# Order of row loads and result stores on the sync queue in the sorted-expert pair loop of layer 0

A Trainium2 kernel in raw Bass, reviewed for correctness before it was run.

## The reference

~~~python
import numpy as np
import jax
import jax.numpy as jnp
def _softmax(x, axis=-1):
    return jax.nn.softmax(x, axis=axis)
def _gelu(x):
    return jax.nn.gelu(x, approximate=True)
def _silu(x):
    return jax.nn.silu(x)
def _sigmoid(x):
    return jax.nn.sigmoid(x)
def _layernorm(x, axis=-1, eps=1e-05):
    m = jnp.mean(x, axis=axis, keepdims=True)
    v = jnp.var(x, axis=axis, keepdims=True)
    return (x - m) / jnp.sqrt(v + eps)
def _scatter_add(tgt, idx, src, axis=0):
    return tgt.at[idx].add(src)
def _segment_sum(src, seg, n):
    return jax.ops.segment_sum(src, seg, n)
kernel_name = 'mk_prb_d2_jaxref_r8_318fe0'
def setup_inputs(seed: int=0):
    np.random.seed(seed)
    _w = jnp.asarray
    def _L0_attn_setup():
        import jax, jax.numpy as jnp
        import numpy as np
        HEADS = 4
        DIM_HEAD = 32
        EPS = 1e-05
        key = jax.random.key(seed)
        ks = jax.random.split(key, 6)
        b, n, dim = (8, 512, 128)
        hidden = HEADS * DIM_HEAD
        x = jax.random.normal(ks[0], (b, n, dim), dtype=jnp.float32)
        gamma = jnp.ones((1, 1, dim), dtype=jnp.float32)
        beta = jnp.zeros((1, 1, dim), dtype=jnp.float32)
        w_qkv = jax.random.normal(ks[1], (dim, hidden * 3), dtype=jnp.float32) / np.sqrt(dim)
        w_out = jax.random.normal(ks[2], (hidden, dim), dtype=jnp.float32) / np.sqrt(hidden)
        b_out = jnp.zeros((dim,), dtype=jnp.float32)
        return {'x': x, 'gamma': gamma, 'beta': beta, 'w_qkv': w_qkv, 'w_out': w_out, 'b_out': b_out}
    _L0_attn_in = _L0_attn_setup()
    def _L0_ffn_setup():
        import jax, jax.numpy as jnp
        import numpy as np
        DIM = 128
        HIDDEN = 256
        N_EXPERTS = 8
        TOP_K = 2
        EPS = 1e-06
        def rms_norm(x, scale, eps=EPS):
            ms = jnp.mean(jnp.square(x.astype(jnp.float32)), axis=-1, keepdims=True)
            s = scale.astype(jnp.float32) * jax.lax.rsqrt(ms + eps)
            return x * s.astype(x.dtype)
        def moe_linear(xf, ids, W):
            E = W.shape[0]
            out = jnp.zeros((xf.shape[0], W.shape[1]), dtype=xf.dtype)
            for e in range(E):
                out = out + jnp.where((ids == e)[:, None], xf @ W[e].T, 0.0)
            return out
        key = jax.random.key(seed)
        k1, k2, k3, k4 = jax.random.split(key, 4)
        x = jax.random.normal(k1, (4, 512, DIM), dtype=jnp.float32)
        norm_scale = jnp.ones((DIM,), dtype=jnp.float32)
        w_router = jax.random.normal(k2, (N_EXPERTS, DIM), dtype=jnp.float32) / np.sqrt(DIM)
        lim_up = np.sqrt(6.0 / (DIM + 2 * HIDDEN))
        w_up = jax.random.uniform(k3, (N_EXPERTS, 2 * HIDDEN, DIM), dtype=jnp.float32, minval=-lim_up, maxval=lim_up)
        lim_dn = np.sqrt(6.0 / (HIDDEN + DIM))
        w_down = jax.random.uniform(k4, (N_EXPERTS, DIM, HIDDEN), dtype=jnp.float32, minval=-lim_dn, maxval=lim_dn)
        return {'x': x, 'norm_scale': norm_scale, 'w_router': w_router, 'w_up': w_up, 'w_down': w_down}
    _L0_ffn_in = _L0_ffn_setup()
    def _L1_attn_setup():
        import math
        import jax, jax.numpy as jnp
        import numpy as np
        HEADS = 16
        DIM_HEAD = 64
        NUM_NULL_KV = 2
        ATTN_SCALE = 8.0
        LN_EPS = 1e-05
        def _alibi_slopes(heads):
            start = 2.0 ** (-2.0 ** (-(math.log2(heads) - 3.0)))
            return np.array([start * start ** i for i in range(heads)], dtype=np.float32)
        def _l2norm(t):
            return t / jnp.maximum(jnp.linalg.norm(t, axis=-1, keepdims=True), 1e-12)
        key = jax.random.key(seed)
        ks = jax.random.split(key, 5)
        b, n, dim = (4, 256, 128)
        return {'x': jax.random.normal(ks[0], (b, n, dim), dtype=jnp.float32), 'gamma': jnp.ones((dim,), dtype=jnp.float32), 'w_q': jax.random.normal(ks[1], (dim, HEADS * DIM_HEAD), dtype=jnp.float32) * 0.02, 'w_kv': jax.random.normal(ks[2], (dim, 2 * HEADS * DIM_HEAD), dtype=jnp.float32) * 0.02, 'null_kv': jax.random.normal(ks[3], (HEADS, 2 * NUM_NULL_KV, DIM_HEAD), dtype=jnp.float32), 'q_scale': jnp.ones((DIM_HEAD,), dtype=jnp.float32), 'k_scale': jnp.ones((DIM_HEAD,), dtype=jnp.float32), 'w_out': jax.random.normal(ks[4], (HEADS * DIM_HEAD, dim), dtype=jnp.float32) * 0.02}
    _L1_attn_in = _L1_attn_setup()
    def _L1_ffn_setup():
        import jax, jax.numpy as jnp
        import numpy as np
        N_EXPERTS = 8
        N_GROUP = 4
        TOPK_GROUP = 2
        TOP_K = 2
        HIDDEN = 128
        INTER = 256
        B, S = (1, 128)
        def _grouped_topk(scores):
            T, E = scores.shape
            per_group = E // N_GROUP
            group_scores = scores.reshape(T, N_GROUP, per_group).max(-1)
            _, gidx = jax.lax.top_k(group_scores, TOPK_GROUP)
            gmask = jnp.zeros((T, N_GROUP), scores.dtype).at[jnp.arange(T)[:, None], gidx].set(1.0)
            smask = jnp.repeat(gmask, per_group, axis=1)
            masked = jnp.where(smask > 0, scores, 0.0)
            topk_w, topk_ids = jax.lax.top_k(masked, TOP_K)
            topk_w = topk_w / topk_w.sum(-1, keepdims=True)
            return (topk_ids, topk_w)
        key = jax.random.key(seed)
        k1, k2, k3, k4 = jax.random.split(key, 4)
        return {'hidden_states': jax.random.normal(k1, (B, S, HIDDEN), jnp.float32), 'gate_w': jax.random.normal(k2, (N_EXPERTS, HIDDEN), jnp.float32) * 0.02, 'w13_weight': jax.random.normal(k3, (N_EXPERTS, 2 * INTER, HIDDEN), jnp.float32) * 0.02, 'w2_weight': jax.random.normal(k4, (N_EXPERTS, HIDDEN, INTER), jnp.float32) * 0.02}
    _L1_ffn_in = _L1_ffn_setup()
    _d = {'L0_attn_x': _L0_attn_in['x'], 'L0_attn_gamma': _L0_attn_in['gamma'], 'L0_attn_beta': _L0_attn_in['beta'], 'L0_attn_w_qkv': _L0_attn_in['w_qkv'], 'L0_attn_w_out': _L0_attn_in['w_out'], 'L0_attn_b_out': _L0_attn_in['b_out'], 'L0_ffn_norm_scale': _L0_ffn_in['norm_scale'], 'L0_ffn_w_router': _L0_ffn_in['w_router'], 'L0_ffn_w_up': _L0_ffn_in['w_up'], 'L0_ffn_w_down': _L0_ffn_in['w_down'], 'L1_attn_gamma': _L1_attn_in['gamma'], 'L1_attn_w_q': _L1_attn_in['w_q'], 'L1_attn_w_kv': _L1_attn_in['w_kv'], 'L1_attn_null_kv': _L1_attn_in['null_kv'], 'L1_attn_q_scale': _L1_attn_in['q_scale'], 'L1_attn_k_scale': _L1_attn_in['k_scale'], 'L1_attn_w_out': _L1_attn_in['w_out'], 'L1_ffn_gate_w': _L1_ffn_in['gate_w'], 'L1_ffn_w13_weight': _L1_ffn_in['w13_weight'], 'L1_ffn_w2_weight': _L1_ffn_in['w2_weight']}
    _x0 = _d['L0_attn_x']
    _d['L0_attn_x'] = jax.random.normal(jax.random.fold_in(jax.random.key(seed), 1), (8, 256, 128), dtype=_x0.dtype)
    del _x0
    return _d
def reference(L0_attn_x, L0_attn_gamma, L0_attn_beta, L0_attn_w_qkv, L0_attn_w_out, L0_attn_b_out, L0_ffn_norm_scale, L0_ffn_w_router, L0_ffn_w_up, L0_ffn_w_down, L1_attn_gamma, L1_attn_w_q, L1_attn_w_kv, L1_attn_null_kv, L1_attn_q_scale, L1_attn_k_scale, L1_attn_w_out, L1_ffn_gate_w, L1_ffn_w13_weight, L1_ffn_w2_weight):
    def _L0_attn_ref(x, gamma, beta, w_qkv, w_out, b_out):
        import jax, jax.numpy as jnp
        import numpy as np
        HEADS = 4
        DIM_HEAD = 32
        EPS = 1e-05
        b, n, dim = x.shape
        mean = jnp.mean(x, axis=2, keepdims=True)
        var = jnp.var(x, axis=2, keepdims=True)
        xn = (x - mean) / jnp.sqrt(var + EPS) * gamma + beta
        qkv = jnp.einsum('bnc,ck->bnk', xn, w_qkv)
        q, k, v = jnp.split(qkv, 3, axis=2)
        def to_heads(t):
            return t.reshape(b, n, HEADS, DIM_HEAD)
        q, k, v = (to_heads(q), to_heads(k), to_heads(v))
        q = q * DIM_HEAD ** (-0.5)
        k = jax.nn.softmax(k, axis=1)
        context = jnp.einsum('bnhd,bnhe->bhde', k, v)
        out = jnp.einsum('bhde,bnhd->bnhe', context, q)
        out = out.reshape(b, n, HEADS * DIM_HEAD)
        out = jnp.einsum('bnk,kc->bnc', out, w_out) + b_out
        return out + x
    def _L0_ffn_ref(x, norm_scale, w_router, w_up, w_down):
        import jax, jax.numpy as jnp
        import numpy as np
        DIM = 128
        HIDDEN = 256
        N_EXPERTS = 8
        TOP_K = 2
        EPS = 1e-06
        def rms_norm(x, scale, eps=EPS):
            ms = jnp.mean(jnp.square(x.astype(jnp.float32)), axis=-1, keepdims=True)
            s = scale.astype(jnp.float32) * jax.lax.rsqrt(ms + eps)
            return x * s.astype(x.dtype)
        def moe_linear(xf, ids, W):
            E = W.shape[0]
            out = jnp.zeros((xf.shape[0], W.shape[1]), dtype=xf.dtype)
            for e in range(E):
                out = out + jnp.where((ids == e)[:, None], xf @ W[e].T, 0.0)
            return out
        B, S, D = x.shape
        skip = x
        xn = rms_norm(x, norm_scale)
        scores = (xn @ w_router.T).astype(jnp.float32)
        scores_topk, idx = jax.lax.top_k(scores, TOP_K)
        weights = jax.nn.softmax(scores_topk, axis=-1)
        xf = jnp.broadcast_to(xn[..., None, :], (B, S, TOP_K, D)).reshape(-1, D)
        ids = idx.reshape(-1)
        up = moe_linear(xf, ids, w_up)
        u, gate = jnp.split(up, 2, axis=-1)
        h = u * jax.nn.silu(gate)
        down = moe_linear(h, ids, w_down)
        down = down.reshape(B, S, TOP_K, D)
        out = jnp.sum(down * weights[..., None].astype(down.dtype), axis=-2)
        return out + skip
    def _L1_attn_ref(x, gamma, w_q, w_kv, null_kv, q_scale, k_scale, w_out):
        import math
        import jax, jax.numpy as jnp
        import numpy as np
        HEADS = 16
        DIM_HEAD = 64
        NUM_NULL_KV = 2
        ATTN_SCALE = 8.0
        LN_EPS = 1e-05
        def _alibi_slopes(heads):
            start = 2.0 ** (-2.0 ** (-(math.log2(heads) - 3.0)))
            return np.array([start * start ** i for i in range(heads)], dtype=np.float32)
        def _l2norm(t):
            return t / jnp.maximum(jnp.linalg.norm(t, axis=-1, keepdims=True), 1e-12)
        b, n, dim = x.shape
        mu = jnp.mean(x, axis=-1, keepdims=True)
        var = jnp.mean(jnp.square(x - mu), axis=-1, keepdims=True)
        xn = (x - mu) * jax.lax.rsqrt(var + LN_EPS) * gamma
        q = (xn @ w_q).reshape(b, n, HEADS, DIM_HEAD).transpose(0, 2, 1, 3)
        kv = xn @ w_kv
        k, v = jnp.split(kv, 2, axis=-1)
        k = k.reshape(b, n, HEADS, DIM_HEAD).transpose(0, 2, 1, 3)
        v = v.reshape(b, n, HEADS, DIM_HEAD).transpose(0, 2, 1, 3)
        nkv = null_kv.reshape(HEADS, NUM_NULL_KV, 2, DIM_HEAD)
        nk = jnp.broadcast_to(nkv[:, :, 0][None], (b, HEADS, NUM_NULL_KV, DIM_HEAD))
        nv = jnp.broadcast_to(nkv[:, :, 1][None], (b, HEADS, NUM_NULL_KV, DIM_HEAD))
        k = jnp.concatenate([nk, k], axis=2)
        v = jnp.concatenate([nv, v], axis=2)
        q = _l2norm(q) * q_scale
        k = _l2norm(k) * k_scale
        sim = jnp.einsum('bhid,bhjd->bhij', q, k) * ATTN_SCALE
        j = n + NUM_NULL_KV
        rows = jnp.arange(n)
        cols = jnp.arange(j)
        dist = -jnp.abs(cols[None, :] - (rows[:, None] + NUM_NULL_KV)).astype(sim.dtype)
        slopes = jnp.asarray(_alibi_slopes(HEADS))
        sim = sim + dist[None, None] * slopes[None, :, None, None]
        causal_mask = cols[None, :] > rows[:, None] + NUM_NULL_KV
        neg = -jnp.finfo(sim.dtype).max
        sim = jnp.where(causal_mask[None, None], neg, sim)
        attn = jax.nn.softmax(sim, axis=-1)
        out = jnp.einsum('bhij,bhjd->bhid', attn, v)
        out = out.transpose(0, 2, 1, 3).reshape(b, n, HEADS * DIM_HEAD)
        return out @ w_out
    def _L1_ffn_ref(hidden_states, gate_w, w13_weight, w2_weight):
        import jax, jax.numpy as jnp
        import numpy as np
        N_EXPERTS = 8
        N_GROUP = 4
        TOPK_GROUP = 2
        TOP_K = 2
        HIDDEN = 128
        INTER = 256
        B, S = (1, 128)
        def _grouped_topk(scores):
            T, E = scores.shape
            per_group = E // N_GROUP
            group_scores = scores.reshape(T, N_GROUP, per_group).max(-1)
            _, gidx = jax.lax.top_k(group_scores, TOPK_GROUP)
            gmask = jnp.zeros((T, N_GROUP), scores.dtype).at[jnp.arange(T)[:, None], gidx].set(1.0)
            smask = jnp.repeat(gmask, per_group, axis=1)
            masked = jnp.where(smask > 0, scores, 0.0)
            topk_w, topk_ids = jax.lax.top_k(masked, TOP_K)
            topk_w = topk_w / topk_w.sum(-1, keepdims=True)
            return (topk_ids, topk_w)
        Bm, Sm, H = hidden_states.shape
        x = hidden_states.reshape(-1, H)
        T = x.shape[0]
        scores = jax.nn.softmax(x @ gate_w.T, axis=-1)
        topk_ids, topk_w = _grouped_topk(scores)
        combine = jnp.zeros((T, N_EXPERTS), x.dtype).at[jnp.arange(T)[:, None], topk_ids].add(topk_w)
        gu = jnp.einsum('th,eih->tei', x, w13_weight)
        gate, up = (gu[..., :INTER], gu[..., INTER:])
        act = jax.nn.silu(gate) * up
        act = act * combine[:, :, None]
        out = jnp.einsum('tei,ehi->th', act, w2_weight)
        return out.reshape(Bm, Sm, H)
    x = L0_attn_x
    xn = _layernorm(x, axis=-1)
    x = x + _L0_attn_ref(xn, L0_attn_gamma, L0_attn_beta, L0_attn_w_qkv, L0_attn_w_out, L0_attn_b_out) + _L0_ffn_ref(xn, L0_ffn_norm_scale, L0_ffn_w_router, L0_ffn_w_up, L0_ffn_w_down)
    xn = _layernorm(x, axis=-1)
    x = x + _L1_attn_ref(xn, L1_attn_gamma, L1_attn_w_q, L1_attn_w_kv, L1_attn_null_kv, L1_attn_q_scale, L1_attn_k_scale, L1_attn_w_out) + _L1_ffn_ref(xn, L1_ffn_gate_w, L1_ffn_w13_weight, L1_ffn_w2_weight)
    return x
_drawn_inputs = setup_inputs
def setup_inputs(seed=0):
    import zlib
    import numpy as np
    out = dict(_drawn_inputs(seed))
    spreads = {'L0_attn_gamma': (1.0, 0.6),
     'L0_attn_beta': (0.0, 0.1),
     'L0_attn_b_out': (0.0, 0.1),
     'L0_ffn_norm_scale': (1.0, 0.567),
     'L1_attn_gamma': (1.0, 0.6),
     'L1_attn_q_scale': (1.0, 0.6),
     'L1_attn_k_scale': (1.0, 0.6)}
    factors = {'L1_attn_w_q': 3.581,
     'L1_attn_w_kv': 2.904,
     'L1_attn_null_kv': 3.992,
     'L1_ffn_gate_w': 8.0,
     'L1_ffn_w13_weight': 8.0,
     'L1_ffn_w2_weight': 8.0}
    for name, (base, spread) in spreads.items():
        noise = np.random.default_rng([zlib.crc32(name.encode()), seed]).standard_normal(out[name].shape)
        drawn = base * np.exp(spread * noise) if base else spread * noise
        out[name] = jnp.asarray(drawn.astype(out[name].dtype))
    for name, factor in factors.items():
        out[name] = (out[name] * factor).astype(out[name].dtype)
    return out
~~~

## The kernel before

This version deadlocked:

~~~text
DeadlockException: Deadlock detected!
simulate(): machine quiescent with 5 timeline(s) still parked — deadlock:
  core 0 I-1638: parked on SemWait { wait: SyncWait { sync_type: semaphore, id: 180, ant_name: Some("pairpe_turn"), wait_mode: sem_ge_imm, wait_value: Some(5), wait_reg: None }, receive_overhead_ns: 4 }
  core 0 I-318: parked on SemWait { wait: SyncWait { sync_type: semaphore, id: 163, ant_name: Some("rows_stored"), wait_mode: sem_ge_imm, wait_value: Some(320), wait_reg: None }, receive_overhead_ns: 8 }
  core 0 I-3976: parked on SemWait { wait: SyncWait { sync_type: semaphore, id: 184, ant_name: Some("pairact_xh"), wait_mode: sem_ge_imm, wait_value: Some(5), wait_reg: None }, receive_overhead_ns: 11 }
  core 0 I-7820: parked on SemWait { wait: SyncWait { sync_type: semaphore, id: 159, ant_name: Some("rows_loaded0"), wait_mode: sem_ge_imm, wait_value: Some(32), wait_reg: None }, receive_overhead_ns: 12 }
  core 0 I-85: parked on SemWait { wait: SyncWait { sync_type: semaphore, id: 187, ant_name: Some("pairact_out"), wait_mode: sem_ge_imm, wait_value: Some(1), wait_reg: None }, receive_overhead_ns: 0 }
  Core 0: PE waits for SP, SP waits for ACT, ACT waits for PE.
  Core 0: PE is stuck at I-7820 (EventSemaphore, just before kernel.py:1112): rows_loaded0 (Sem159) is 16 and must be >= 32. SP I-87 (DMACopy, kernel.py:358) would add 16, but comes 1 instruction after I-85, where SP is stuck; 3 more instructions would add to it.
[cut]
~~~

Parts that the change does not touch are left out, as marked.

~~~python
from contextlib import ExitStack
import numpy as np
import concourse.bass as bass
from concourse import mybir
F32 = mybir.dt.float32
F32R = mybir.dt.float32r
U32 = mybir.dt.uint32
ALU = mybir.AluOpType
ACT = mybir.ActivationFunctionType
AX = mybir.AxisListType
P = 128
B, S, D = 8, 256, 128
T = S // P
TILES = B * T
E = 8
HID = 256
HB = HID // P
H0, DH0 = 4, 32
H1, DH1 = 16, 64
HD1 = H1 * DH1
HP = H1 // 2
NULL = 2
KEYS = NULL + S
SIM_SCALE = 8.0
GROUPS = 4
LN_EPS, RMS_EPS = 1e-5, 1e-6
HALF = 8
STEPS = T * HP
ROUND = STEPS + 6
PIECES = 2 * ROUND
NULL_PARTS = (0, 32, 64)
NULL_ROWS = 96
FAR = 1e38
FMAX = float(np.finfo(np.float32).max)
PAIRS = (2 * TILES + E) // 2
SLOTS = 2 * PAIRS
ROWS = SLOTS * P
EXPERT_AT = [2, 4, 6, 8, 10, 12, 14, 16]
RING = 6
# ... lines 40 to 61 left out
def build(nc, x, w_small, w_up0, w_dn0, w_qk1, w_v1, w_out1, w_up1, w_dn1, null_k, null_v, consts, distance, out):
    ctx = ExitStack()
    with ctx:
        def sb(name, shape, dt=F32):
            return ctx.enter_context(nc.sbuf_tensor(name, shape, dt))
        def sem(name):
            return ctx.enter_context(nc.semaphore(name))
        def progress(name, names):
            return Progress(sem(name), names)
        sorted_rows = nc.dram_tensor("sorted_rows", (ROWS, D), F32, kind="Internal").ap()
        expert_rows = nc.dram_tensor("expert_rows", (ROWS, D), F32, kind="Internal").ap()
# ... lines 73 to 164 left out
        one = sb("one", [P, 2, T, E])
        cw = sb("cw", [P, T, E])
        qk = sb("qk", [P, 2, T, HD1])
        sq = tin[:].rearrange("p t d -> p (t d)")
        ss = sb("ss", [P, 2, T, H1])
        rn = sb("rn", [P, 2, T, H1])
        qkT = sb("qkT", [P, HP * (S + KEYS)])
        qT = qkT[:, 0:HP * S].rearrange("p (h n) -> p h n", h=HP)
        kT = qkT[:, HP * S:].rearrange("p (h n) -> p h n", h=HP)
        v = sb("v", [P, T, HD1])
        th = [sb(f"th{i}", [P, HB * S]) for i in range(2)]
        mneg = sb("mneg", [P, T, H1])
        lsum = sb("lsum", [P, T, H1])
        rl = sb("rl", [P, T, H1])
        prb = [sb(f"prb{i}", [P, 2, KEYS]) for i in range(2)]
        prT = [sb(f"prT{i}", [P, 2, S]) for i in range(3)]
        pn3 = sb("pn3", [P, NULL_ROWS], F32R)
        pnT = sb("pnT", [NULL_ROWS, P], F32R)
        oT = sb("oT", [P, 4, P])
        x_all = qk[:, 0].rearrange("p t n -> p (t n)").rearrange("p (i d) -> p i d", d=D)
        z_all = qk[:, 1].rearrange("p t n -> p (t n)").rearrange("p (i d) -> p i d", d=D)
        used_z = qk[:, 1].rearrange("p t n -> p (t n)")
        keT = [used_z[:, i * S:(i + 1) * S] for i in range(3)]
        ctxT = [used_z[:, 3 * S + i * P:3 * S + (i + 1) * P] for i in range(2)]
        vk = [used_z[:, 4 * S + i * 512:4 * S + (i + 1) * 512].rearrange("p (a t c) -> p a t c", a=2, t=T) for i in range(2)]
        zT = qkT[:, 0:B * S].rearrange("p (b n) -> p b n", b=B)
        xaT_all = qkT[:, B * S:2 * B * S].rearrange("p (b n) -> p b n", b=B)
        zeros = v[:].rearrange("p t n -> p (t n)")
        dist = prb[0][:, 0]
        nk_sq = prT[0][0:NULL * H1, 0, 0:2 * DH1].rearrange("p (a d) -> p a d", a=2)
        def flat(t):
            return t[:].rearrange("p e n -> p (e n)")
        QUARTER = E * 2 * HID // 4
        def quarter(t, c):
            return flat(t)[:, c * QUARTER:(c + 1) * QUARTER]
        def raw_up(layer, c):
            if layer == 0:
                return bias[:].rearrange("p h n -> p (h n)")[:, c * QUARTER:(c + 1) * QUARTER]
            return (flat(xf_all) if c < 2 else moe_buf)[:, c % 2 * QUARTER:(c % 2 + 1) * QUARTER]
        def two_banks(name):
            return ctx.enter_context(nc.psum_tensor(name, [P, 1024], F32))
        b_upA, b_upB, b_rest, b_last = two_banks("b_upA"), two_banks("b_upB"), two_banks("b_rest"), two_banks("b_last")
        b_gate, b_up = b_upA[:, 0:512], b_upA[:, 512:1024]
        b_sim = [b_upB[:, 0:512], b_upB[:, 512:1024]]
        b_prT, b_y = b_rest[:, 0:512], b_rest[:, 512:1024]
        b_pv, b_front = b_last[:, 0:512], b_last[:, 512:1024]
        turn_ring = [b_gate, b_up, *b_sim]
        mix_ring = [*turn_ring, b_pv, b_front]
        b_logit, b_count = b_y, b_prT
        pair_up = [b_upA, b_upB]
        pair_T = [b_pv, b_front]
        b_hidT, b_rows = b_prT, b_y
        def proj_bank(b, n):
            return turn_banks[n % 3] if b == 0 else b_front
        turn_banks = [b_front, *b_sim]
        def turn_bank(name):
            return turn_banks[TURNS.index(name) % 3]
        x_in = [sem(f"x_in{g}") for g in range(B)]
        small_in, const_in, up0_in, dn0_in = (sem(n) for n in ("small_in", "const_in", "up0_in", "dn0_in"))
        wqk_in, wv_in, wout_in, dn1_in, null_in, dist_in = (sem(n) for n in ("wqk_in", "wv_in", "wout_in", "dn1_in", "null_in", "dist_in"))
        up1_in = [sem(f"up1_in{i}") for i in range(2)]
        half_set, warm_set = sem("half_set"), sem("warm_set")
        pad_set = sem("pad_set")
        bias_set = sem("bias_set")
        qscale_set = sem("qscale_set")
        up_hi, up_lo = [sem(f"up_hi{i}") for i in range(2)], [sem(f"up_lo{i}") for i in range(2)]
        wqk_hi, wqk_lo = sem("wqk_hi"), sem("wqk_lo")
        null_dve, null_pool, null_pe = sem("null_dve"), sem("null_pool"), sem("null_pe")
        nv_in, nv_zero, nv_high, nv_set = (sem(n) for n in ("nv_in", "nv_zero", "nv_high", "nv_set"))
        zero_set, zero_in = sem("zero_set"), sem("zero_in")
        row_stats, row_aggr, row_var, row_sd, row_r = (sem(n) for n in ("row_stats", "row_aggr", "row_var", "row_sd", "row_r"))
        z_set, z_turned, zT_set, xaT_set, logit_set, router0_set = (
            sem(n) for n in ("z_set", "z_turned", "zT_set", "xaT_set", "logit_set", "router0_set"))
        xf_set, keep_set, acc_set = sem("xf_set"), sem("keep_set"), sem("acc_set")
        routed, counted = sem("routed"), sem("counted")
        gap_exp = sem("gap_exp")
        scattered = sem("scattered")
        kT_null = sem("kT_null")
        rows_loaded = [sem(f"rows_loaded{i}") for i in range(4)]
        rows_stored = sem("rows_stored")
        rows_taken = [sem(f"rows_taken{i}") for i in range(2)]
        out_stored = sem("out_stored")
        QKT = [f"qkT{n}" for n in range(8)]
        PROJ = [f"proj{n}" for n in range(8)]
        TURNS = QKT[:4] + [x for n in range(4) for x in (f"qkT{n + 4}", f"v{n}")]
        SS = lambda n: [f"ss{n}", f"floor{n}"]
        LN = lambda r: [f"stats{r}", f"aggr{r}"]
        mix_pe = {n: sem(f"mixpe_{n}") for n in ("qk", "vk", "ctx", "mix", "out")}
        mix_act = {n: sem(f"mixact_{n}") for n in ("kexp", "vk", "mix")}
        mix_dve = {n: sem(f"mixdve_{n}") for n in ("nkmax", "rksum", "qsT", "ctxT", "add")}
        pair_pe = {n: sem(f"pairpe_{n}") for n in ("turn", "up", "hidT", "down")}
        pair_act = {n: sem(f"pairact_{n}") for n in ("xh", "th", "hidT", "out")}
        pair_dve = {n: sem(f"pairdve_{n}") for n in ("xl", "ga", "hid")}
        pe_f1 = progress("pe_f1", ["T1", "logit1"] + PROJ + TURNS)
        act_f1 = progress("act_f1", ["xaT1", "xfT1", "xa_h", "rexp0", "rexp1"] + [x for n in range(8) for x in (f"proj{n}", f"sq{n}")] + TURNS + ["xfh1"])
        pool_f1 = progress("pool_f1", ["var0", "rstd0", "var1", "rstd1"] + [f"rn{n}" for n in range(8)] + ["xfl1"])
        unit = progress("unit", [f"nrm{n}" for n in range(8)])
        dve_f1 = progress("dve_f1", ["first", "x1"] + LN(0) + ["xn1"] + LN(1) + ["tin1", "xa_l", "rt1", "nrmax"]
                          + [x for n in range(8) for x in SS(n)]
                          + ["rsum", "prob", "group", "gmax", "gidx", "gidxf", "gone", "gmask", "masked", "max", "idx", "idxf"]
                          + ["den1", "rden", "rdenh", "tw1", "one1", "cw1"])
        pe_moe = progress("pe_moe", moe_order(["g"], ["dn"], ["u"]))
        act_moe = progress("act_moe", moe_order(["th"], []))
        dve_moe = progress("dve_moe", moe_order(["ga"], ["y"], ["hid"]))
        def piece_of(n):
            return n // 4, n // 2 % 2, n % 2
        def unit_vectors(engine, n):
            w, t, g = piece_of(n)
            part = qk[:, w, t, g * 512:g * 512 + 512].rearrange("p (h d) -> p h d", h=HALF)
            norms = rn[:, w, t, g * HALF:(g + 1) * HALF]
            engine.tensor_tensor(part, part, norms.unsqueeze(2).to_broadcast([P, HALF, DH1]), ALU.mult)\
                .then_inc(*unit(f"nrm{n}"))
        def expert_before(b, e):
            return (b, e - 1) if e else (b - 1, E - 1)
        def head_order(per_step):
            return [n for p in range(ROUND) for n in per_step(p)]
        def halves_at(p, late):
            return [(p - late) // 4] if p >= late and (p - late) % 4 == 0 and (p - late) // 4 < STEPS // 4 else []
        def pe_head_steps(p):
            out = [f"pnT{h}" for h in halves_at(p, 6)] + [f"op{h}" for h in halves_at(p, 8)]
            if p < STEPS:
                out += [f"simA{p}", f"simB{p}"]
            out += [f"prT{p - 1}"] * (1 <= p <= STEPS)
            out += [f"pv{p - 3}"] * (3 <= p < STEPS + 3)
            return out + [f"pvn{h}" for h in halves_at(p, 6)]
        def dve_head_steps(p):
            out = [f"add{h}" for h in halves_at(p, 8)] + [f"pnT{h}" for h in halves_at(p, 6)]
            if 1 <= p <= STEPS:
                out += [f"norm{p - 1}"]
            if p < STEPS:
                out += [f"simA{p}", f"simB{p}", f"rl{p}"]
            return out
        def act_head_steps(p):
            out = [f"oT{h}" for h in halves_at(p, 7)]
            out += [f"exp{ab}{p}" for ab in "AB"] if p < STEPS else []
            return out + [f"prT{p - 1}"] * (1 <= p <= STEPS)
        pe_heads = progress("pe_heads", head_order(pe_head_steps))
        dve_heads = progress("dve_heads", head_order(dve_head_steps))
        act_heads = progress("act_heads", head_order(act_head_steps))
        pool_heads = progress("pool_heads", [f"{n}{p}" for p in range(STEPS) for n in ("pnh", "pnl")])
        def heads(step):
            return lambda b, p: step(b, p) if b >= 0 else None
        def front(front1, i):
            return lambda b, p: front1(b + 1, 2 * p + i) if b + 1 < B else None
        def all_rounds(*steps):
            for b in range(-1, B):
                for p in range(ROUND):
                    for step in steps:
                        step(b, p)
        raw_qk = zeros
        ZEROINGS = len(range(0, ROWS * D // P, 2 * HD1))
        PROJ_AT = [10 + 3 * n for n in range(8)]
        SQUARE_AT = [k + 1 for k in PROJ_AT]
        ROOT_AT = [k + 2 for k in PROJ_AT]
        route = progress("route", ["lg", "max0", "hit0", "named0", "least0", "pick0", "rest", "max1", "hit1", "named1", "least1", "pick1",
                                   "both", "rank", "gap", "before", "fill", "ntile", "upto", "base", "first", "place", "own0", "own1",
                                   "posf0", "posf1", "pos", "past", "slotf", "slots", "den", "w0", "w1", "share"])
        def ROUTED(name):
            return route.sem, route.index[name]
        pair_h, pair_l = (xa_h, xf_h), (xa_l, xf_l)
        def pair_th(s):
            return th[s % 2][:].rearrange("p (t n) -> p t n", t=2)
        def pair_half(s, which):
            return pair_up[s % 2][:].rearrange("p (t n) -> p t n", t=2)[:, :, which * HID:(which + 1) * HID]
        def half_tiles(h):
            return slice(h * TILES // 2, (h + 1) * TILES // 2)
        block = ctx.enter_context(nc.Block())
        @block.sync
        def _(sp):
            sp.sem_inc(out_stored, 16)
            for g in range(B):
                sp.dma_start(x_all[:, T * g:T * g + T], x[g].rearrange("(t p) d -> p t d", p=P)).then_inc(x_in[g], 16)
                if g == 1:
                    sp.dma_start(cst[:], consts).then_inc(const_in, 16)
                    sp.dma_start(small[:], w_small).then_inc(small_in, 16)
            sp.wait_ge(zero_set, 1)
            flat_rows = sorted_rows.rearrange("(p r) d -> p (r d)", p=P)
            for at in range(0, ROWS * D // P, 2 * HD1):
                n = min(2 * HD1, ROWS * D // P - at)
                sp.dma_start(flat_rows[:, at:at + n], zeros[:, 0:n]).then_inc(zero_in, 16)
            sp.dma_start(bias[:].rearrange("p h n -> p (h n)")[:, 0:4 * QUARTER], w_up0).then_inc(up0_in, 16)
            sp.dma_start(dist, distance).then_inc(dist_in, 16)
            sp.dma_start(nkw[:].rearrange("p a d -> p (a d)"), null_k).then_inc(null_in, 16)
            sp.wait_ge(zero_in, 16 * ZEROINGS)
            sp.dma_start(raw_qk, w_qk1).then_inc(wqk_in, 16)
            for row in NULL_PARTS:
                sp.dma_start(raw_nv[row:row + NULL * HALF].rearrange("p a d -> p (a d)"), null_v).then_inc(nv_in, 16)
            sp.dma_start(flat(down), w_dn0).then_inc(dn0_in, 16)
            sp.dma_start(wv1[:], w_v1).then_inc(wv_in, 16)
            sp.dma_start(wout1[:].rearrange("p h c -> p (h c)"), w_out1).then_inc(wout_in, 16)
            def load_rows(s):
                if s >= 4:
                    sp.wait_ge(pair_pe["turn"], s - 3)
                sp.dma_start(rows_in[s % 4], sorted_rows[2 * s * P:2 * (s + 1) * P].rearrange("(t p) d -> p t d", p=P))\
                    .then_inc(rows_loaded[s % 4], 16)
            sp.wait_ge(scattered, 16 * 2 * TILES)
            for s in range(4):
                load_rows(s)
            sp.dma_start(flat(xf_all), w_up1[:, 0:2 * QUARTER]).then_inc(up1_in[0], 16)
            for s in range(PAIRS):
                sp.wait_ge(pair_act["out"], s + 1)
                sp.dma_start(expert_rows[2 * s * P:2 * (s + 1) * P].rearrange("(t p) d -> p t d", p=P), rows_out[s % 2])\
                    .then_inc(rows_stored, 16)
                if s + 4 < PAIRS:
                    load_rows(s + 4)
            sp.wait_ge(rows_stored, 16 * PAIRS)
            sp.dma_start(moe_buf[:, 0:2 * QUARTER], w_up1[:, 2 * QUARTER:4 * QUARTER]).then_inc(up1_in[1], 16)
            sp.dma_start(flat(down), w_dn1).then_inc(dn1_in, 16)
            for b in range(B):
                sp.wait_ge(*dve_heads.at(b, f"add{STEPS // 4 - 1}"))
                sp.wait_ge(*dve_moe.at(b, f"y{E - 1}"))
                sp.dma_start(out[b].rearrange("(t p) d -> p t d", p=P), acc1[:]).then_inc(out_stored, 16)
            sp.wait_ge(out_stored, 16 * (B + 1))
        @block.gpsimd
        def _(pool):
            for prog in (pool_f1, unit, pool_heads):
                pool.sem_inc(prog.sem, 2 * prog.per)
            nc.gpsimd.memset(halves[:], -0.5).then_inc(half_set, 1)
            nc.gpsimd.memset(nvbd[:].bitcast(F32), 0.0).then_inc(nv_zero, 1)
            nc.gpsimd.memset(pn3[:].bitcast(F32), 0.0).then_inc(nv_zero, 1)
            for h in range(2):
                pool.wait_ge(row_r, 6 * h + 6)
                for i in range(TILES)[half_tiles(h)]:
                    ins = nc.gpsimd.tensor_scalar(xf_all[:, i], x_all[:, i], rowmv[:, i, 0:1], rowr[:, 2, i:i + 1], ALU.subtract, ALU.mult)
                ins.then_inc(xf_set, 1)
            pool.wait_ge(zero_in, 16 * ZEROINGS)
            pool.wait_ge(xf_set, 2)
            pool.wait_ge(*ROUTED("pos"))
            for k in range(2):
                for i in range(TILES):
                    nc.gpsimd.indirect_dma_start(out=sorted_rows, out_offset=bass.IndirectOffsetOnAxis(ap=pos[:, k, i:i + 1], axis=0),
                                                 in_=xf_all[:, i], in_offset=None).then_inc(scattered, 16)
            pool.wait_ge(scattered, 16 * 2 * TILES)
            pool.wait_ge(null_dve, 3)
            pool.wait_ge(half_set, 1)
            nc.gpsimd.tensor_tensor(nk_ss[:, 2:4], nk_ss[:, 0:2], halves[0:NULL * H1, 0:2], ALU.pow).then_inc(null_pool, 1)
            pool.wait_ge(nv_high, 3)
            pool.wait_ge(nv_in, 48)
            low = slice(NULL_PARTS[2], NULL_PARTS[2] + NULL * HALF)
            nc.gpsimd.tensor_tensor(nvbd[low], raw_nv[low], nvbd[low].bitcast(F32), ALU.subtract).then_inc(nv_set, 1)
            def take_rows(b):
                if b == 0:
                    pool.wait_ge(nv_set, 1)
                    pool.wait_ge(rows_stored, 16 * PAIRS)
                pool.wait_ge(*dve_f1.at(b - 2, "x1"))
                for t in range(T):
                    for k in range(2):
                        nc.gpsimd.indirect_dma_start(out=taken_rows[b % 2][:, t, k], out_offset=None, in_=expert_rows,
                                                     in_offset=bass.IndirectOffsetOnAxis(ap=pos[:, k, T * b + t:T * b + t + 1], axis=0))\
                            .then_inc(rows_taken[b % 2], 16)
                pool.wait_ge(rows_taken[b % 2], 16 * 2 * T * (b // 2 + 1))
            def inverse_std(b, r, eps=LN_EPS):
                pool.wait_ge(*dve_f1.at(b, f"aggr{r}"))
                nc.gpsimd.tensor_scalar(var[r][:], mv[r][:, :, 1], eps, None, ALU.add).then_inc(*pool_f1(f"var{r}"))
                pool.wait_ge(*pool_f1.at(b, f"var{r}"))
                nc.gpsimd.tensor_tensor(rstd[r][:], var[r][:], halves[:, 0:T], ALU.pow).then_inc(*pool_f1(f"rstd{r}"))
            def front1(b, k):
                if k in (1, 4):
                    inverse_std(b, k // 4)
                if k == 12 and b + 1 < B:
                    take_rows(b + 1)
                for n in [n for n in range(8) if k == ROOT_AT[n]]:
                    w, t, g = piece_of(n)
                    hs = slice(g * HALF, (g + 1) * HALF)
                    pool.wait_ge(*dve_f1.at(b, f"floor{n}"))
                    nc.gpsimd.tensor_tensor(rn[:, w, t, hs], ss[:, w, t, hs], halves[:, 0:HALF], ALU.pow).then_inc(*pool_f1(f"rn{n}"))
                    if b:
                        pool.wait_ge(*pool_f1.at(b, f"rn{n}"))
                        unit_vectors(nc.gpsimd, n)
                if k == PIECES - 1:
                    pool.wait_ge(*act_f1.at(b, "xfh1"))
                    pool.wait_ge(*pe_moe.at(b - 1, f"u{E - 1}"))
                    nc.gpsimd.tensor_tensor(xf_l[:], xfT[:], xf_h[:].bitcast(F32), ALU.subtract).then_inc(*pool_f1("xfl1"))
            def scores(b, p):
                if 1 <= p <= STEPS:
                    p1 = p - 1
                    if p1 >= 4 and p1 % 4 == 0:
                        pool.wait_ge(*pe_heads.at(b, f"pnT{p1 // 4 - 1}"))
                    if p1 == 0:
                        pool.wait_ge(nv_zero, 2)
                        pool.wait_ge(*pe_heads.at(b - 1, f"pnT{STEPS // 4 - 1}"))
                    pool.wait_ge(*dve_heads.at(b, f"norm{p1}"))
                    at = p1 % 4 * 2 * NULL
                    null = prb[p1 % 2][:, :, 0:NULL]
                    part = pn3[:].rearrange("p (g c) -> p g c", c=32)[:, :, at:at + 2 * NULL].rearrange("p g (i j) -> p g i j", i=2)
                    for g in (0, 2):
                        ins = nc.gpsimd.tensor_copy(part[:, g], null)
                    ins.then_inc(*pool_heads(f"pnh{p1}"))
                    pool.wait_ge(*pool_heads.at(b, f"pnh{p1}"))
                    nc.gpsimd.tensor_tensor(part[:, 1], null, part[:, 0].bitcast(F32), ALU.subtract).then_inc(*pool_heads(f"pnl{p1}"))
            take_rows(0)
            all_rounds(heads(scores), front(front1, 0), front(front1, 1))
        @block.scalar
        def _(act):
            for prog in (act_f1, act_moe, act_heads):
                act.sem_inc(prog.sem, 2 * prog.per)
            for h in range(2):
                act.wait_ge(row_var, 3 * h + 3)
                tiles = half_tiles(h)
                nc.scalar.activation(rowsd[:, :, tiles], rowvar[:, :, tiles], ACT.Sqrt).then_inc(row_sd, 1)
            def turned(g):
                act.wait_ge(z_turned, g + 1)
                nc.scalar.activation(zT[:, g], turn_ring[g % 4][:, 0:S], ACT.Copy).then_inc(zT_set, 1)
            def attention_input(g):
                act.wait_ge(small_in, 16)
                act.wait_ge(zT_set, g + 1)
                nc.scalar.activation(xaT_all[:, g], zT[:, g], ACT.Identity, bias=beta0, scale=gamma0).then_inc(xaT_set, 1)
            for g in range(B):
                turned(g)
            for g in range(B):
                attention_input(g)
            act.wait_ge(*ROUTED("gap"))
            nc.scalar.activation(share[:, 1], share[:, 0], ACT.Exp).then_inc(gap_exp, 1)
            act.wait_ge(keep_set, 3)
            for i in range(TILES):
                ins = nc.scalar.activation(acc_all[:, i], x_all[:, i], ACT.Identity, bias=keep[:, 1, i:i + 1], scale=keep[:, 0, i:i + 1])
            ins.then_inc(acc_set, 1)
            def split_up(layer, c):
                act.wait_ge(up1_in[c // 2] if layer else up0_in, 16)
                if layer:
                    nc.scalar.activation(quarter(up_h, c), raw_up(1, c), ACT.Copy).then_inc(up_hi[1], 1)
                else:
                    nc.scalar.activation(quarter(up_h, c), raw_up(0, c), ACT.Copy, scale=rms_scale).then_inc(up_hi[0], 1)
            def biases(heads):
                act.wait_ge(dist_in, 16)
                act.wait_ge(up_lo[0], 4)
                for h in heads:
                    nc.scalar.activation(bias[:, h], dist, ACT.Copy, scale=slopes()[h]).then_inc(bias_set, 1)
            def mixing(tick):
                if tick < B:
                    g = tick
                    act.wait_ge(mix_dve["nkmax"], g + 1)
                    if g >= 3:
                        act.wait_ge(mix_pe["vk"], g - 2)
                    nc.scalar.activation(keT[g % 3], mix_ring[g % RING][:, S:2 * S], ACT.Exp, bias=nkmax[:, g:g + 1], accum_out=ksum[:, 0, g:g + 1])\
                        .then_inc(mix_act["kexp"], 1)
                if 0 <= tick - 1 < B:
                    g = tick - 1
                    act.wait_ge(mix_pe["vk"], g + 1)
                    if g >= 2:
                        act.wait_ge(mix_pe["ctx"], g - 1)
                    nc.scalar.activation(vk[g % 2].rearrange("p a t c -> p (a t c)"), mix_ring[g % RING], ACT.Copy).then_inc(mix_act["vk"], 1)
                if 0 <= tick - 3 < B:
                    g = tick - 3
                    act.wait_ge(mix_pe["mix"], g + 1)
                    if g >= 2:
                        act.wait_ge(mix_pe["out"], g - 1)
                    nc.scalar.activation(mix[g % 2][:], mix_ring[g % RING][:, P:P + D], ACT.Copy).then_inc(mix_act["mix"], 1)
            for tick in range(B + 5):
                mixing(tick)
                if 1 <= tick < 5:
                    split_up(0, tick - 1)
                if 5 <= tick < 7:
                    act.wait_ge(wqk_in, 16)
                    c = slice((tick - 5) * HD1, (tick - 4) * HD1)
                    nc.scalar.activation(wqk_h[:, c], raw_qk[:, c], ACT.Copy).then_inc(wqk_hi, 1)
                if tick >= 7:
                    biases(range(2 * (tick - 7), 2 * (tick - 6)))
            biases(range(12, H1))
            act.wait_ge(nv_in, 48)
            act.wait_ge(nv_zero, 1)
            for row in NULL_PARTS:
                rows = slice(row, row + NULL * HALF)
                nc.scalar.activation(nvbd[rows], raw_nv[rows], ACT.Copy).then_inc(nv_high, 1)
            def pair_input(s):
                act.wait_ge(pair_pe["turn"], s + 1)
                if s >= 2:
                    act.wait_ge(pair_pe["up"], s - 1)
                nc.scalar.activation(pair_h[s % 2][:], pair_T[s % 2][:, 0:2 * P], ACT.Copy).then_inc(pair_act["xh"], 1)
            def pair_gate(s):
                act.wait_ge(pair_pe["up"], s + 1)
                if s >= 2:
                    act.wait_ge(pair_pe["hidT"], s - 1)
                nc.scalar.activation(pair_th(s), pair_half(s, 1), ACT.Tanh, scale=0.5).then_inc(pair_act["th"], 1)
            def pair_hidden(s):
                act.wait_ge(pair_pe["hidT"], s + 1)
                if s >= 2:
                    act.wait_ge(pair_pe["down"], s - 1)
                nc.scalar.activation(hidT[s % 2].rearrange("p a q -> p (a q)"), b_hidT, ACT.Copy).then_inc(pair_act["hidT"], 1)
            def pair_out(s):
                act.wait_ge(pair_pe["down"], s + 1)
                if s >= 2:
                    act.wait_ge(rows_stored, 16 * (s - 1))
                nc.scalar.activation(rows_out[s % 2].rearrange("p t d -> p (t d)"), b_rows[:, 0:2 * D], ACT.Copy).then_inc(pair_act["out"], 1)
            for s in range(2):
                pair_input(s)
            for s in range(PAIRS + 2):
                if s < PAIRS:
                    pair_gate(s)
                if s + 2 < PAIRS:
                    pair_input(s + 2)
                if s >= 2:
                    pair_out(s - 2)
                if 1 <= s <= PAIRS:
                    pair_hidden(s - 1)
            def front1(b, k):
                if k == 8:
                    act.wait_ge(*pe_f1.at(b, "T1"))
                    act.wait_ge(*pe_f1.at(b - 1, "v3"))
                    nc.scalar.activation(xaT[:], b_front[:, 0:S], ACT.Copy, scale=gamma1).then_inc(*act_f1("xaT1"))
                    act.wait_ge(*pool_f1.at(b - 1, "xfl1"))
                    nc.scalar.activation(xfT[:], b_front[:, S:2 * S], ACT.Copy).then_inc(*act_f1("xfT1"))
                    act.wait_ge(*act_f1.at(b, "xaT1"))
                    nc.scalar.activation(xa_h[:], xaT[:], ACT.Copy).then_inc(*act_f1("xa_h"))
                if k == 10:
# ... lines 570 to 640 left out
        def _(dve):
# ... lines 642 to 828 left out
            for s in range(2):
                pair_input(s)
            for s in range(PAIRS):
                pair_act_on(s)
                if s + 2 < PAIRS:
                    pair_input(s + 2)
                if s == 0:
# ... lines 836 to 1032 left out
        def _(pe):
# ... lines 1034 to 1147 left out
            for s in range(2):
                pair_turn(s)
            for s in range(PAIRS + 2):
                if s < PAIRS:
                    pair_ups(s)
                if s + 2 < PAIRS:
                    pair_turn(s + 2)
                if s >= 2:
                    pair_down(s - 2)
                if 1 <= s <= PAIRS:
                    pair_hidden(s - 1)
            pe.wait_ge(null_dve, 4)
# ... lines 1160 to 1320 left out
SMALL, SMALL_COLS = table([("wq0", P), ("wk0", P), ("wv0", P), ("wout0", D), ("router0", E), ("router1", E), ("b_out", D),
                           ("gamma0", 1), ("beta0", 1), ("rms", 1), ("gamma1", 1), ("qs2", 1), ("ks2", 1)])
CONST, CONST_COLS = table([("ident", P), ("ones", P), ("head_mask", P), ("iota8", E), ("below", P), ("iota_neg", E), ("restart", P),
# ... lines 1324 to 1343 left out
def kernel(**inputs):
# ... lines 1345 to 1381 left out
    args = [nc.dram_tensor(n, v.shape, _mybir.dt.from_np(v.dtype), kind="ExternalInput").ap() for n, v in arrays.items()]
    args.append(nc.dram_tensor("result", (B, S, D), _mybir.dt.float32, kind="ExternalOutput").ap())
# ... lines 1384 to 1387 left out
~~~

## The change

Layer 0's mixture of experts sorts token rows by expert into DRAM and runs them as 20 pairs of 128-row tiles through a software pipeline over SP, ACT, DVE and PE. The sync engine streams pairs through four `rows_in` buffers and stores each result from two `rows_out` buffers. The change issues the load of pair s+4 before waiting for the result of pair s. The turn and input stages, which run ahead of the output stage, then receive their rows without depending on an output that comes later in the same engine's program.

~~~diff
--- before.py
+++ after.py
@@ -361,13 +361,13 @@
             for s in range(4):
                 load_rows(s)
             sp.dma_start(flat(xf_all), w_up1[:, 0:2 * QUARTER]).then_inc(up1_in[0], 16)
             for s in range(PAIRS):
+                if s + 4 < PAIRS:
+                    load_rows(s + 4)
                 sp.wait_ge(pair_act["out"], s + 1)
                 sp.dma_start(expert_rows[2 * s * P:2 * (s + 1) * P].rearrange("(t p) d -> p t d", p=P), rows_out[s % 2])\
                     .then_inc(rows_stored, 16)
-                if s + 4 < PAIRS:
-                    load_rows(s + 4)
             sp.wait_ge(rows_stored, 16 * PAIRS)
             sp.dma_start(moe_buf[:, 0:2 * QUARTER], w_up1[:, 2 * QUARTER:4 * QUARTER]).then_inc(up1_in[1], 16)
             sp.dma_start(flat(down), w_dn1).then_inc(dn1_in, 16)
             for b in range(B):
~~~

## The check

The check is the build for the chip, then a run in the instruction-level simulator with its race detector on. The run must end, and the outputs must be finite and agree with the reference within bounds. The ways it can end:

A. it passes
B. a data race: two accesses to the same memory (SBUF, PSUM or DRAM) that nothing orders, a PSUM bank conflict among them
C. a semaphore race: a wait that different increments can meet, or an increment or clear that is not ordered with a wait and can change what the wait sees
D. deadlock or hang: instructions wait on each other for ever, whether the build finds the cycle, the simulator stops, or the run times out
E. NaN or inf turns up in an output or on the way
F. wrong values: finite, but they differ from the reference by more than the check allows
G. a read of memory that was never written or still holds another tile's data, or an access out of bounds
H. the build refuses the kernel: no space, an operand or instruction that the hardware rules do not allow, or a check of the builder such as low-precision accumulation
I. the chip stops the program with an error

## The review, before the run

**The old cycle.** `PAIRS` is 20. In trip i, ACT runs `pair_gate(i)`, `pair_input(i+2)`, `pair_out(i-2)`, `pair_hidden(i-1)`. At i=2, `pair_input(4)` needs `turn >= 5`, so PE needs `rows_loaded[0] >= 32`, which `load_rows(4)` supplies. SP used to put that load behind `wait_ge(pair_act["out"], 1)`, and `pair_out(0)` follows `pair_input(4)` in ACT's program.

Now trip s issues load s+4 first, waiting only for `turn >= s+1`. Result s needs input s+4, whose load is already issued. The cycle is gone for every s from 0 to 15. Trips 16 to 19 only store.

**Other engines in the pair loop.**
- ACT and PE use the same stage order: stage i, input or turn i+2, out or down i-2, hidden i-1.
- `pair_hidden(i-1)` on ACT needs PE's hidden i-1 and down i-3, both available. `pair_out(i-2)` needs down i-2, whose input hidden i-2 came one trip earlier.
- `pair_out(s)` needs store s-2, which SP issues after result s-2. No new cycle appears in the visible code.
- DVE was parked on `pairact_xh >= 5`, downstream of the same blockage.

**`rows_in`.** Load s overwrites slot s%4 only after `sp.wait_ge(pair_pe["turn"], s - 3)`, so turn s-4 is complete. Each slot has its own `rows_loaded[s % 4]`. The next load on a slot follows a turn that waited for the previous full count. The slots receive five loads each. Safe.

**DRAM.** Zeroing is awaited through `zero_in` before the scatter. The scatter is awaited at `16 * 2 * TILES` before any load. `expert_rows` is gathered only after `rows_stored >= 320`. These are full counts, so completion order does not matter.

**Weights loaded over old buffers.** `xf_all` is overwritten after the complete scatter. `moe_buf` and `down` are overwritten after all 20 stores, hence after all downs. These look ordered.

**`rows_stored`: least trust.** All 20 stores increment this one semaphore, yet ACT waits on partial counts: `act.wait_ge(rows_stored, 16 * (s - 1))` before rewriting `rows_out[s % 2]`.

Take s=2. ACT wants store 0 finished and waits for 16. But `pair_out(1)` has no store wait and comes earlier on ACT. It raises `pair_act["out"]` to 2, and SP may then issue store 1.

Between stores 0 and 1, SP waits only for `turn >= 2` and `out >= 2`, never for store 0's completion. No direct wait keeps both stores from being in flight, each bringing 16. If both are, a mixture of partial engine completions can meet the wait while store 0 still reads `rows_out[0]`.

The same holds for every later s, as far as direct waits go. Reaching 16(s-1) is meant to prove stores 0 to s-2 complete, but store s-1 may already contribute. The previous output wait orders only stores up to s-3.

The Trainium skill's DMA page says completion is not FIFO per issuing engine and asks for one semaphore per in-flight slot. Sharing SP does not repair this. Actual timing may keep the stores apart, but no direct wait does.

`rows_loaded` and `rows_taken` are split by slot. `out_stored` is single, but store b is issued only after DVE has written `acc1`, so one store is open at a time. `rows_stored` is the exception. The change does not touch it, but lets execution reach `pair_out(2)` for the first time.

The repair is one store semaphore per `rows_out` slot. ACT would wait for 16·(s//2) on slot s%2, and the final waits would cover both slots' 160.

**Remaining doubt.** Routing, expert selection, overlays and layer 1 are largely hidden, and everything past the gather has not run in the shown trace. A race detector that treats one queue's completions as ordered would accept the store waits. Shapes and dtypes are unchanged by the move.

Chances: A 0.22, B 0.13, C 0.45, D 0.06, E 0.02, F 0.07, G 0.02, H 0.02, I 0.01.

Forecast: C.

## The result

The version failed with a semaphore race.

~~~text
SemaphoreRace: Activation (I-1837) waits for semaphore $163 rows_stored >= 256, which can be met by SP (I-147) (incremented it to 256) and also by SP (I-149) (incremented it to 272): on hardware the wait may pass after either.
~~~

## The repair

A later version passed the same check. Against the failing version:

~~~diff
--- before.py
+++ after.py
@@ -235,19 +235,19 @@
         row_stats, row_aggr, row_var, row_sd, row_r = (sem(n) for n in ("row_stats", "row_aggr", "row_var", "row_sd", "row_r"))
         z_set, z_turned, zT_set, xaT_set, logit_set, router0_set = (
             sem(n) for n in ("z_set", "z_turned", "zT_set", "xaT_set", "logit_set", "router0_set"))
         xf_set, keep_set, acc_set = sem("xf_set"), sem("keep_set"), sem("acc_set")
         routed, counted = sem("routed"), sem("counted")
         gap_exp = sem("gap_exp")
         scattered = sem("scattered")
         kT_null = sem("kT_null")
         rows_loaded = [sem(f"rows_loaded{i}") for i in range(4)]
-        rows_stored = sem("rows_stored")
+        rows_stored = [sem(f"rows_stored{i}") for i in range(2)]
         rows_taken = [sem(f"rows_taken{i}") for i in range(2)]
         out_stored = sem("out_stored")
         QKT = [f"qkT{n}" for n in range(8)]
         PROJ = [f"proj{n}" for n in range(8)]
         TURNS = QKT[:4] + [x for n in range(4) for x in (f"qkT{n + 4}", f"v{n}")]
         SS = lambda n: [f"ss{n}", f"floor{n}"]
         LN = lambda r: [f"stats{r}", f"aggr{r}"]
         mix_pe = {n: sem(f"mixpe_{n}") for n in ("qk", "vk", "ctx", "mix", "out")}
         mix_act = {n: sem(f"mixact_{n}") for n in ("kexp", "vk", "mix")}
@@ -360,20 +360,21 @@
             sp.wait_ge(scattered, 16 * 2 * TILES)
             for s in range(4):
                 load_rows(s)
             sp.dma_start(flat(xf_all), w_up1[:, 0:2 * QUARTER]).then_inc(up1_in[0], 16)
             for s in range(PAIRS):
                 if s + 4 < PAIRS:
                     load_rows(s + 4)
                 sp.wait_ge(pair_act["out"], s + 1)
                 sp.dma_start(expert_rows[2 * s * P:2 * (s + 1) * P].rearrange("(t p) d -> p t d", p=P), rows_out[s % 2])\
-                    .then_inc(rows_stored, 16)
-            sp.wait_ge(rows_stored, 16 * PAIRS)
+                    .then_inc(rows_stored[s % 2], 16)
+            for i in range(2):
+                sp.wait_ge(rows_stored[i], 16 * PAIRS // 2)
             sp.dma_start(moe_buf[:, 0:2 * QUARTER], w_up1[:, 2 * QUARTER:4 * QUARTER]).then_inc(up1_in[1], 16)
             sp.dma_start(flat(down), w_dn1).then_inc(dn1_in, 16)
             for b in range(B):
                 sp.wait_ge(*dve_heads.at(b, f"add{STEPS // 4 - 1}"))
                 sp.wait_ge(*dve_moe.at(b, f"y{E - 1}"))
                 sp.dma_start(out[b].rearrange("(t p) d -> p t d", p=P), acc1[:]).then_inc(out_stored, 16)
             sp.wait_ge(out_stored, 16 * (B + 1))
         @block.gpsimd
         def _(pool):
@@ -399,19 +400,20 @@
             pool.wait_ge(half_set, 1)
             nc.gpsimd.tensor_tensor(nk_ss[:, 2:4], nk_ss[:, 0:2], halves[0:NULL * H1, 0:2], ALU.pow).then_inc(null_pool, 1)
             pool.wait_ge(nv_high, 3)
             pool.wait_ge(nv_in, 48)
             low = slice(NULL_PARTS[2], NULL_PARTS[2] + NULL * HALF)
             nc.gpsimd.tensor_tensor(nvbd[low], raw_nv[low], nvbd[low].bitcast(F32), ALU.subtract).then_inc(nv_set, 1)
             def take_rows(b):
                 if b == 0:
                     pool.wait_ge(nv_set, 1)
-                    pool.wait_ge(rows_stored, 16 * PAIRS)
+                    for i in range(2):
+                        pool.wait_ge(rows_stored[i], 16 * PAIRS // 2)
                 pool.wait_ge(*dve_f1.at(b - 2, "x1"))
                 for t in range(T):
                     for k in range(2):
                         nc.gpsimd.indirect_dma_start(out=taken_rows[b % 2][:, t, k], out_offset=None, in_=expert_rows,
                                                      in_offset=bass.IndirectOffsetOnAxis(ap=pos[:, k, T * b + t:T * b + t + 1], axis=0))\
                             .then_inc(rows_taken[b % 2], 16)
                 pool.wait_ge(rows_taken[b % 2], 16 * 2 * T * (b // 2 + 1))
             def inverse_std(b, r, eps=LN_EPS):
                 pool.wait_ge(*dve_f1.at(b, f"aggr{r}"))
@@ -538,19 +540,19 @@
                 nc.scalar.activation(pair_th(s), pair_half(s, 1), ACT.Tanh, scale=0.5).then_inc(pair_act["th"], 1)
             def pair_hidden(s):
                 act.wait_ge(pair_pe["hidT"], s + 1)
                 if s >= 2:
                     act.wait_ge(pair_pe["down"], s - 1)
                 nc.scalar.activation(hidT[s % 2].rearrange("p a q -> p (a q)"), b_hidT, ACT.Copy).then_inc(pair_act["hidT"], 1)
             def pair_out(s):
                 act.wait_ge(pair_pe["down"], s + 1)
                 if s >= 2:
-                    act.wait_ge(rows_stored, 16 * (s - 1))
+                    act.wait_ge(rows_stored[s % 2], 16 * (s // 2))
                 nc.scalar.activation(rows_out[s % 2].rearrange("p t d -> p (t d)"), b_rows[:, 0:2 * D], ACT.Copy).then_inc(pair_act["out"], 1)
             for s in range(2):
                 pair_input(s)
             for s in range(PAIRS + 2):
                 if s < PAIRS:
                     pair_gate(s)
                 if s + 2 < PAIRS:
                     pair_input(s + 2)
                 if s >= 2:
~~~

## Why

**The fault.** All 20 stores of the pair loop raise one semaphore, through `.then_inc(rows_stored, 16)`. ACT does not wait for the total. It waits for an intermediate count: `act.wait_ge(rows_stored, 16 * (s - 1))`, before `pair_out(s)` rewrites `rows_out[s % 2]`. That count is meant to say that stores 0 to s-2 are finished. It only says that so many increments have arrived.

**The message worked out.** The reported value 256 is 16 · (s - 1), so s = 17. Stores are numbered from 0, so the increment to 256 is the sixteenth, store 15, which reads `rows_out[1]`. The increment to 272 is store 16, which reads `rows_out[0]`.

In ACT's code, `pair_out(16)` comes before the wait of `pair_out(17)`. Its activation raises `pair_act["out"]` to 17. That satisfies `sp.wait_ge(pair_act["out"], s + 1)` in SP's trip 16, so SP may issue store 16 while ACT stands at the wait for 256.

Between the two stores SP has no wait for store 15 to complete. From trip 16 on there is not even a load, because `if s + 4 < PAIRS` is false. Stores 15 and 16 can therefore be in flight together, and the increments of either can carry the count to 256. The tool says this: "on hardware the wait may pass after either".

**Relation to the change.** The moved lines did not create the sharing. They removed the deadlock that had stopped ACT before its first `pair_out`. This run got at least as far as `pair_out(17)`.

**The repair.** These lines remove the fault:
- `rows_stored = [sem(f"rows_stored{i}") for i in range(2)]` gives each output slot its own semaphore.
- `.then_inc(rows_stored[s % 2], 16)` raises the semaphore of the slot that is read.
- `act.wait_ge(rows_stored[s % 2], 16 * (s // 2))` waits on that slot alone.

For s = 17 the wait is `rows_stored[1] >= 128`. Stores 1, 3, up to 15 are eight stores and give exactly 128. The next store on that slot is store 17. It needs `pair_act["out"]` at 18, which `pair_out(17)` raises only after this wait. One store per slot is open, so the count has one meaning. This is a cure: it supplies the ordering between the store's read and ACT's overwrite, which the shared count could not prove.

The two loops that wait for `16 * PAIRS // 2`, on SP and in `take_rows`, only follow from the split. The old wait for 320 needed every store and was sound. The new waits ask for 160 on each slot, again all 20. The load order stays as the change left it.

**Not settled.** Waits from s = 2 on have the same form, yet the tool named the one for 256. In trips 0 to 15 a load stands before each store; from trip 16 none does. Whether that, or the timing in the simulator, explains why the earlier waits were not named is not shown. The repaired version passed as a whole, so nothing past this point needed another repair.

## On a chip

It could do harm: if increments of store 16 fill the count while store 15 still reads `rows_out[1]`, ACT overwrites rows that are still on their way to `expert_rows`. The Trainium skill's DMA page reports that two DMAs in flight on one semaphore can pass such a wait early, observed on trn2 as stale data. Whether this kernel's timing would have hit it on a chip is not run.

## The review in hindsight

The forecast was right and the cause was the one that failed. The deciding step was to set the intermediate wait against what SP needs before it issues the next store: "SP waits only for `turn >= 2` and `out >= 2`, never for store 0's completion." It fits stores 15 and 16; for stores 0 and 1 it misses load 5, which SP issues between them and which is complete before `out >= 2`. The review also gave the repair that later passed, slot semaphores with a wait of 16·(s//2) and 160 at the end.

One omission matters, and the sentence it concerns is too wide. The review took s = 2 as the example and added that "The same holds for every later s", without separating trips 0 to 15, where `load_rows(s + 4)` precedes the store, from trips 16 to 19, where nothing but the output wait does. The tool named the first wait whose two candidate stores have no load between them. Working through the end of the loop, where `if s + 4 < PAIRS` turns false, would have pointed at the 256 wait as the barest case.

## What to carry to other kernels

When a loop stores from rotating buffers and all stores raise one semaphore, ask whether the next store can be issued before the wait on the previous count has passed. If it can, and nothing that the issuing engine waited for, directly or through another engine, shows the previous store complete, an intermediate count does not say which store finished, even on one issuing engine; use one semaphore per buffer slot and check that the next increment on it needs the waiter to have passed. A wait for the total of all increments that the semaphore ever receives is not affected by this fault. After a deadlock is removed, recheck the semaphores beyond the old stopping point, because they may never have been exercised.
